# A change to a kernel

A Trainium2 kernel in raw Bass. Each change is traced through the code before it is run; then its result is given, and at the end why.

## The inputs

From the reference program:

~~~python
kernel_name = 'mk_seq_postln_d2_jaxref_r8_18b9cc'
~~~

The reference program's inputs, by name, type and shape:

~~~text
L0_attn_x: float32 [4, 1024, 128]
L0_attn_Mq: float32 [128, 512]
L0_attn_Mk: float32 [128, 512]
L0_attn_Mv: float32 [128, 128]
L0_ffn_q_w: float32 [128, 128]
L0_ffn_q_b: float32 [128]
L0_ffn_k_w: float32 [128, 64]
L0_ffn_k_b: float32 [64]
L0_ffn_v_w: float32 [128, 64]
L0_ffn_v_b: float32 [64]
L0_ffn_o_w: float32 [128, 128]
L0_ffn_o_b: float32 [128]
L0_ffn_router_w: float32 [128, 8]
L0_ffn_router_b: float32 [8]
L0_ffn_w1: float32 [8, 128, 256]
L0_ffn_b1: float32 [8, 256]
L0_ffn_w2: float32 [8, 256, 128]
L0_ffn_b2: float32 [8, 128]
L1_attn_W1: float32 [128, 128]
L1_attn_conv_w: float32 [128, 1, 3]
L1_attn_conv_b: float32 [128]
L1_attn_A: float32 [256]
L1_attn_Wb: float32 [256, 128]
L1_attn_bb: float32 [256]
L1_attn_Wc: float32 [128, 256]
L1_attn_bc: float32 [128]
L1_attn_Wd: float32 [128, 128]
L1_attn_bd: float32 [128]
L1_attn_Wdelta: float32 [256, 128]
L1_attn_bdelta: float32 [256]
L1_attn_W2: float32 [128, 128]
L1_attn_Wlast: float32 [128, 128]
L1_ffn_gate_w: float32 [8, 128]
L1_ffn_gate_b: float32 [8]
L1_ffn_w1: float32 [8, 512, 128]
L1_ffn_b1: float32 [8, 512]
L1_ffn_w2: float32 [8, 128, 512]
L1_ffn_b2: float32 [8, 128]
~~~

## The kernel

This version passes the check below. Parts that the changes do not touch are left out, as marked.

~~~python
from contextlib import ExitStack
import concourse.bass as bass
import numpy as np
from concourse import mybir
F32 = mybir.dt.float32
F32R = mybir.dt.float32r
ACT = mybir.ActivationFunctionType
ALU = mybir.AluOpType
AX = mybir.AxisListType.X
ds = bass.ds
D = 128
B, S = 4, 1024
N = B * S
TILE = 128
TILES = N // TILE
PAD = TILE
TAIL = S
BANK = 512
G = 8
EPS = 1e-5
E = 8
class Core:
    def __init__(self, nc, stack):
        self.nc, self.stack, self.sems = nc, stack, []
    def sb(self, name, shape, dt=F32, stack=None):
        return (stack or self.stack).enter_context(self.nc.sbuf_tensor(name, shape, dt))
    def ps(self, name, shape, stack):
        return stack.enter_context(self.nc.psum_tensor(name, shape, F32))
    def sem(self, name):
        self.sems.append(self.nc.alloc_semaphore(name=name))
        return self.sems[-1]
# ... lines 32 to 37 left out
    sem = core.sem(f"{name}_loaded")
    with nc.Block() as block:
        @block.sync
        def _(sp):
            for dst, src in loads:
                sp.dma_start(dst, src).then_inc(sem, 16)
            sp.wait_ge(sem, 16 * len(loads))
def layer_norm_stage(core, name, src, dst, mean_w, loads=()):
    nc = core.nc
    CH = N // BANK
    CREDIT = 2
# ... lines 49 to 63 left out
        turn = core.sem(f"{name}_turn")
# ... lines 65 to 75 left out
            def _(sp):
                for to, at in loads:
                    sp.dma_start(to, at).then_inc(loaded, 16)
                if loads:
                    sp.wait_ge(loaded, 16 * len(loads))
# ... lines 81 to 137 left out
def values_stage(core, name, xT, w_v, values, width, dve_work):
    nc = core.nc
    PER = BANK // D
    with ExitStack() as st:
        acc = core.ps(f"{name}_acc", [D, 2, PER, D], st)
        done = core.sem(f"{name}_projected")
        copied = core.sem(f"{name}_copied")
        with nc.Block() as block:
            @block.tensor
            def _(pe):
                for c in range(TILES // PER):
                    if c >= 2:
                        pe.wait_ge(copied, c - 1)
                    for t in range(PER):
                        tile = c * PER + t
                        last = nc.tensor.matmul(acc[:, c % 2, t, 0:width], xT[:, PAD + tile * TILE:PAD + (tile + 1) * TILE],
                                                w_v, start=True, stop=True)
                    last.then_inc(done, 1)
            block.vector(dve_work)
            @block.scalar
            def _(act):
                for c in range(TILES // PER):
                    act.wait_ge(done, c + 1)
                    nc.scalar.activation(values[:, c * PER:(c + 1) * PER, :],
                                         acc[:, c % 2, :, 0:width],
                                         ACT.Copy).then_inc(copied, 1)
# ... lines 164 to 180 left out
        copied = core.sem("a_copied")
# ... lines 182 to 188 left out
        y_done = core.sem("a_y_done")
        loaded = core.sem("a_loaded")
        CREDIT = G
# ... lines 192 to 198 left out
            def _(sp):
                for to, at in loads:
                    sp.dma_start(to, at).then_inc(loaded, 16)
                sp.wait_ge(loaded, 16 * len(loads))
# ... lines 203 to 318 left out
KPH = 4
GROUPS = 4
MAX_ROWS = 16
UNITS = S // TILE
BLOCKS_OF = 2 * GROUPS
BLOCKS_ALL = B * BLOCKS_OF
PAIRS = 16
# ... lines 326 to 351 left out
    for part in range(PARTS_OF):
        for kind in kinds:
# ... lines 354 to 361 left out
    CH = N // BANK
# ... lines 363 to 371 left out
        acc = core.ps("ln0_values", [D, 2, BANK], st)
# ... lines 373 to 391 left out
            def _(sp):
                sp.wait_ge(tiles.split_done, 2)
                for g in range(GROUPS):
                    spread_group(sp, tiles, 0, g, (0,), tiles.spread[g])
# ... lines 396 to 514 left out
def second_attention_order(number):
    items, pair, at = [], 0, 0
    n = number % BLOCKS_OF
    first = n % GROUPS == 0
    last = first and number > 0
    for u in range(UNITS):
        half = 0
        for kind in "EMEEMEW" if first and u == 2 else "EMEwEMEw":
# ... lines 523 to 537 left out
        if last and u in (1, 3, 6):
            items.append(("S F  O"[u - 1], None, None))
        if n in (1, 2) and u == 0 and number < BLOCKS_ALL - BLOCKS_OF:
            items.append(("P", n - 1, None))
# ... lines 542 to 548 stand in the diff
    w_group, w_out, values, split_done, spread = tiles.w_group, tiles.w_out, tiles.values, tiles.split_done, tiles.spread
    with ExitStack() as st:
        ring = core.ps("m_ring", [D, 3, BANK], st)
        acc = core.ps("m_acc", [D, BANK], st)
        pairs = core.ps("m_pairs", [D, 2, 2, BANK], st)
# ... lines 554 to 557 left out
        identr = core.sb("m_ident", [D, D], F32R, st)
# ... lines 559 to 564 left out
        ready = core.sem("m_ready")
# ... lines 566 to 568 left out
        ring_taken = core.sem("m_ring_taken")
        pair_full = core.sem("m_pair_full")
        pair_taken = core.sem("m_pair_taken")
# ... lines 572 to 577 left out
        sums_done = core.sem("m_sums_done")
        log_done = core.sem("m_log_done")
# ... lines 580 to 585 stand in the diff
        START = []
        UNIT_AT = {}
        for number, items in enumerate(ORDER):
            START.append(len(KINDS))
            for kind, which, u in items:
# ... lines 591 to 597 stand in the diff
        BY_VECTOR = [sum(kind == "C" for kind in KINDS[:at + 1]) for at in range(len(KINDS))]
        def by_scalar(at):
            return at + 1 - BY_VECTOR[at]
        with nc.Block() as block:
            @block.tensor
            def _(pe):
                def bank(at):
                    if at >= 3:
                        if KINDS[at - 3] == "C":
                            pe.wait_ge(q_ready, BY_VECTOR[at - 3])
                        else:
                            pe.wait_ge(ring_taken, by_scalar(at - 3))
# ... lines 610 to 640 left out
                def weigh(number, u, half):
# ... lines 642 to 660 left out
                def finish(f, o):
                    pe.wait_ge(sums_done, f + 1)
                    nc.tensor.matmul(o, pick, sums[:, f % 2, :], start=True, stop=True).then_inc(ring_full, 1)
# ... lines 664 to 669 stand in the diff
                        pe.wait_ge(ready, 1)
                        columns(0, ring[:, 0, :])
                for number in range(BLOCKS_ALL):
                    at = START[number]
                    for kind, which, u in ORDER[number]:
                        if kind == "M":
# ... lines 676 to 681 stand in the diff
                            o = bank(at)
                            at += 1
                            if kind == "E":
# ... lines 685 to 693 left out
                for u in (UNITS - 2, UNITS - 1):
                    for half in range(2):
# ... lines 696 to 701 stand in the diff
                    if head == HEADS[0] and UNITS * number + u >= SLOTS:
                        act.wait_ge(weighed, UNITS * number + u - SLOTS + 1)
                    nc.scalar.activation(probs[:, u % SLOTS, head, :], ring[:, bank, :], ACT.Exp,
                                         scale=0.5).then_inc(ring_taken, 1)
                def plain_copy(batch, half, bank):
                    act.wait_ge(split_done, 2 * batch - 2 + half + 1)
                    nc.scalar.activation(plain[:, half, :], ring[:, bank, :], ACT.Identity,
                                         bias=w_group[:, D:D + 1]).then_inc(ring_taken, 1)
                def take_sums(f):
                    act.wait_ge(weighed, UNITS * GROUPS * (f + 1))
                    nc.scalar.activation(sums[:, f % 2, :], acc[:, :], ACT.Copy).then_inc(sums_done, 1)
# ... lines 713 to 757 left out
            def _(dve):
# ... lines 759 to 785 left out
                for number in range(BLOCKS_ALL):
                    at = START[number]
                    for kind, which, u in ORDER[number]:
                        if kind == "M":
# ... lines 790 to 792 left out
                            if which == PAIRS - LEAD and number + 1 < BLOCKS_ALL:
                                row_maxima(number + 1)
# ... lines 795 to 800 stand in the diff
                    sp.dma_start(k[1][:, g, :].bitcast(F32), tiles.k_init[:, :].bitcast(F32)).then_inc(odd_set, 16)
                    sp.dma_start(q[1][:, g, :].bitcast(F32), xT[:, PAD + N:PAD + N + S]).then_inc(odd_set, 16)
                sp.wait_ge(odd_set, 16 * 2 * GROUPS)
                for batch in range(1, B):
                    sp.wait_ge(split_done, 2 * batch + 2)
                    for g in range(GROUPS):
                        spread_group(sp, tiles, batch, g, (0, 1), spread[g])
                for g in range(GROUPS):
                    sp.wait_ge(spread[g], SPREADS * (2 * B - 1))
            @block.gpsimd
            def _(pool):
# ... lines 812 to 839 left out
                for number in range(BLOCKS_ALL):
# ... lines 841 to 843 left out
                    if n == 0 and batch:
                        pool.wait_ge(weighed, UNITS * number)
                        stage_values(GROUPS - 1, batch)
                    if n > GROUPS and batch + 1 < B:
                        pool.wait_ge(weighed, UNITS * number)
                        stage_values(n - 1 - GROUPS, batch + 1)
                    if n % GROUPS == 0 and number:
                        normalize(number // GROUPS - 1)
# ... lines 852 to 881 stand in the diff
            return a.unsqueeze(1).broadcast_to(big)
        with nc.Block() as block:
            @block.sync
# ... lines 885 to 917 stand in the diff
                pool.wait_ge(lo_done, len(to_split))
            @block.vector
            def _(dve):
                done = [0]
                def then(instruction):
                    done[0] += 1
                    instruction.then_inc(step, 1)
                    dve.wait_ge(step, done[0])
                def reduce(out, a, op):
                    then(nc.vector.tensor_reduce(out[:, :], a[:, :, :], AX, op))
                def tt(out, a, b, op):
                    then(nc.vector.tensor_tensor(out[:, :, :], a, b, op))
                def pick_first(out, a, m, order):
                    tt(cand, a[:, :, :], wide(m), ALU.is_equal)
# ... lines 932 to 941 stand in the diff
                dve.wait_ge(exped, 1)
# ... lines 943 to 952 left out
                tt(gate, p[:, :, :], first[:, :, :], ALU.mult)
                then(nc.vector.tensor_tensor(m1[:, :], m1[:, :], m2[:, :], ALU.add))
# ... lines 955 to 1115 stand in the diff
def convolution_stage(core, x, w, vecs, xa):
    nc = core.nc
    with ExitStack() as st:
        ps = core.ps("c_ps", [D, 2, 2, BANK], st)
        x1 = core.sb("c_x1", [D, 2, S + 2], F32, st)
        left = core.sb("c_left", [D, 2, S], F32, st)
        both = core.sb("c_both", [D, 2, S], F32, st)
# ... lines 1123 to 1132 left out
            def _(pe):
                for b in range(B):
                    if b >= 2:
                        pe.wait_ge(x1_done, b - 1)
                    for h in range(2):
                        last = nc.tensor.matmul(ps[:, b % 2, h, :], w[:, W1_AT, :],
                                                x[:, b * S + h * BANK:b * S + (h + 1) * BANK], start=True, stop=True)
                    last.then_inc(projected, 1)
# ... lines 1141 to 1179 left out
    CH = N // BANK
# ... lines 1181 to 1183 left out
        def tmp(label):
            return core.sb(f"d_{label}", [D, 4, BANK], F32, st)
# ... lines 1186 to 1311 left out
            def _(pool):
                with pool.Fori(0, CH - 1, 2) as c:
                    for q in range(4):
                        pool.wait_ge(inverse_done, 2 * c + q + 5)
                        pool.wait_ge(poly_done, 2 * P * (c + 2) - 3 + q)
                        pool.wait_ge(z2_done, 2 * c + q + 1)
                        nc.gpsimd.tensor_tensor(z[:, q, :], u[:, q, :], inverse[:, q, :], ALU.mult).then_inc(z_done, 1)
# ... lines 1319 to 1329 left out
        bias = core.sb("o_bias", [D, 1], F32, st)
# ... lines 1331 to 1339 left out
        y_done = core.sem("o_y_done")
        turn = core.sem("o_turn")
        CREDIT = 2
# ... lines 1343 to 1378 left out
            def _(act):
                act.preload_act_table_set("silu_and_others")
                act.sem_inc(res_done, CREDIT)
                with act.Fori(0, B) as b:
                    for h in range(2):
                        act.wait_ge(res_ready, 2 * b + h + 1)
                        act.wait_ge(z_done, 2 * b + h + 1)
                        nc.scalar.activation(res[:, h, :], res_ps[:, h, :], ACT.Silu).then_inc(res_done, 1)
# ... lines 1387 to 1404 left out
                def finish(b):
                    for h in range(2):
                        dve.wait_ge(last_ready, 2 * b + h + 1)
                        dve.wait_ge(x_out_done, 2 * b + h + 1)
                        nc.vector.tensor_tensor(y[:, half_of(b, h)], x_out[:, h, :], last_ps[:, h, :],
                                                ALU.add).then_inc(y_done, 1)
# ... lines 1411 to 1436 left out
SORT_TILES = (N + E * (TILE - 1)) // TILE + 1
SORT_TILES += -SORT_TILES % 4
TABLE = SORT_TILES + 2
PER = BANK // D
U32 = mybir.dt.uint32
I32 = mybir.dt.int32
NEXT = 2
def sort_stage(core, src, turning, router_bias, iota, mean_w, before, resets, starts, zeros, scratch, x_tok, slots,
               tile_expert):
    nc = core.nc
    RING, THREE, WIDTH = 4, 3, D + E
    GROUPS = [range(t, min(t + THREE, TILES)) for t in range(0, TILES, THREE)]
    with ExitStack() as st:
        turned = core.ps("q_turned", [TILE, RING, BANK], st)
        earlier = core.ps("q_earlier", [TILE, 2, TILES, E], st)
        big = [TILE, TILES, E]
        def tmp(label, shape=big, dt=F32):
            return core.sb(f"q_{label}", shape, dt, st)
        x, p, left, cand = tmp("x"), tmp("p"), tmp("left"), tmp("cand")
        first, second, gate, chosen = tmp("first"), tmp("second"), tmp("gate"), tmp("chosen")
        m0, total, inv, m1, m2, r, weight, place = (tmp(n, [TILE, TILES]) for n in (
            "m0", "total", "inv", "m1", "m2", "r", "weight", "place"))
# ... lines 1459 to 1462 left out
        rows = tmp("rows", [TILE, TILES, D])
# ... lines 1464 to 1469 left out
        turned_done = core.sem("q_turned_done")
        copied = core.sem("q_copied")
# ... lines 1472 to 1479 left out
        def row(a):
            return a.unsqueeze(1).broadcast_to(big)
        with nc.Block() as block:
            @block.sync
            def _(sp):
                for c in range(SORT_TILES // 8):
                    sp.dma_start(scratch[c * 8 * TILE:(c + 1) * 8 * TILE, :].rearrange("(t p) d -> p t d", p=TILE),
                                 zeros.rearrange("p (t d) -> p t d", d=D)).then_inc(cleared, 16)
                sp.wait_ge(cleared, 16 * (SORT_TILES // 8))
# ... lines 1489 to 1505 left out
            def _(act):
                for c, tiles in enumerate(GROUPS):
                    act.wait_ge(turned_done, c + 1)
                    nc.scalar.activation(x_tok[:, tiles[0]:tiles[-1] + 1, :],
                                         groups(c, len(tiles))[:, :, 0:D], ACT.Copy).then_inc(copied, 1)
                act.wait_ge(to_exp, 1)
                nc.scalar.activation(p[:, :, :], x[:, :, :], ACT.Exp).then_inc(exped, 1)
# ... lines 1513 to 1515 left out
                def then(instruction):
                    done[0] += 1
                    instruction.then_inc(step, 1)
                    dve.wait_ge(step, done[0])
                def reduce(out, a, op):
                    then(nc.vector.tensor_reduce(out[:, :], a[:, :, :], AX, op))
                def tt(out, a, b, op):
                    then(nc.vector.tensor_tensor(out[:, :, :], a, b, op))
# ... lines 1524 to 1596 left out
def sorted_experts_stage(core, scratch, results, tile_expert, w1, w2, b2, b2_mask, select,
                         ident):
    nc = core.nc
    HIDDEN = w2.shape[2]
    REC = HIDDEN * D + HIDDEN
    LOADS = SORT_TILES // PER
    CREDIT = 2
# ... lines 1604 to 1612 left out
        selectr = core.sb("f_selectr", [D, D], F32R, st)
        turned = core.ps("f_turned", [D, 2, PER, TILE], st)
# ... lines 1615 to 1618 left out
        ready = core.sem("f_ready")
        turned_done = core.sem("f_turned_done")
        xs_done = core.sem("f_xs_done")
        weights_done = core.sem("f_weights_done")
        up_done = core.sem("f_up_done")
        low_done = core.sem("f_low_done")
        high_done = core.sem("f_high_done")
        down_done = core.sem("f_down_done")
        out_done = core.sem("f_out_done")
        stored = core.sem("f_stored")
# ... lines 1629 to 1731 left out
def gather_norm_stage(core, results, slots, x_tok, out):
    nc = core.nc
    CH = TILES // PER
    with ExitStack() as st:
# ... lines 1736 to 1751 left out
        stored = core.sem("g_stored")
# ... lines 1753 to 1756 left out
        with nc.Block() as block:
            @block.gpsimd
            def _(pool):
                for t in range(TILES):
                    nc.gpsimd.indirect_dma_start(fetched[:, t, :], None, results,
                                                 bass.IndirectOffsetOnAxis(ap=slots[:, t:t + 1], axis=0)
                                                 ).then_inc(fetched_in[t // PER], 16)
                for c in range(CH):
                    pool.wait_ge(fetched_in[c], 16 * PER)
# ... lines 1766 to 1782 left out
                def then(instruction):
                    done[0] += 1
                    instruction.then_inc(step, 1)
                    dve.wait_ge(step, done[0])
# ... lines 1787 to 1805 left out
            def _(sp):
                for c in range(CH):
                    sp.wait_ge(normed_done, c + 1)
                    sp.dma_start(out[c * PER * TILE:(c + 1) * PER * TILE, :].rearrange("(t p) d -> p t d", p=TILE),
                                 normed[:, four(c), :]).then_inc(stored, 16)
                sp.wait_ge(stored, 16 * CH)
def build(nc, a, out, scratch, results):
    with ExitStack() as stack:
        core = Core(nc, stack)
        xT = core.sb("xT", [D, PAD + N + TAIL])
        y = core.sb("y", [D, S + N + BANK])
        consts = core.sb("consts_sb", [D, a["consts"].shape[1]])
        bias_out = core.sb("bias_out", [D, 1])
# ... lines 1819 to 1824 stand in the diff
            with ExitStack() as st2:
                w_q = core.sb("w_q", [D, G // 2, TILE], F32, st2)
# ... lines 1827 to 1837 left out
                for g in range(GROUPS):
                    ahead.append((tiles.k[0][:, g, :].bitcast(F32), tiles.k_init[:, :].bitcast(F32)))
                    ahead.append((tiles.q[0][:, g, :].bitcast(F32), xT[:, PAD + N:PAD + N + S]))
# ... lines 1841 to 1867 stand in the diff
            xa = core.sb("s_xa", [D, N], F32, st)
            layer_norm_stage(core, "ln1", tokens_x, tokens_y, mean_w, [(w[:, :, :], a["s_w"]), (vecs[:, :], a["s_vecs"])])
# ... lines 1870 to 1875 left out
        with ExitStack() as st:
            w1 = core.sb("e1_w1", [D, E, 4 * D + 4], F32, st)
            w2 = core.sb("e1_w2", [D, E, 4, D], F32, st)
            b2 = core.sb("e1_b2", [D, E, D], F32, st)
            select = core.sb("e1_select", [D, D], F32, st)
# ... lines 1881 to 1895 left out
    ready = core.sem("prepared")
# ... lines 1897 to 1906 left out
    row = np.arange(D)
# ... lines 1908 to 1914 left out
def layouts(inp):
# ... lines 1916 to 1921 left out
        return np.ascontiguousarray(np.concatenate([w, w], axis=2))
# ... lines 1923 to 1931 left out
    v_init = np.zeros((1, GROUPS, UNITS, HG, 32), np.float32)
# ... lines 1933 to 1943 stand in the diff
    e1 = experts(f["L1_ffn_w1"].transpose(0, 2, 1), f["L1_ffn_b1"], f["L1_ffn_w2"].transpose(0, 2, 1),
                 f["L1_ffn_b2"], 4)
    select = np.zeros((D, E, D), np.float32)
    for e in range(E):
        select[[e, E + e], e, :] = 1.0
    iota = np.broadcast_to(np.concatenate([np.arange(1, E + 1), np.arange(E, 0, -1)]), (D, 2 * E))
    e1_b2 = np.zeros((D, E, D), np.float32)
    e1_b2[0], e1_b2[E] = f["L1_ffn_b2"], f["L1_ffn_b2"]
    row = np.arange(D)
# ... lines 1953 to 1995 left out
    results = nc.dram_tensor("sorted_results", (SORT_TILES * TILE, D), F32).ap()
# ... lines 1997 to 1999 left out
~~~

## The check

Each version is built for the chip and then run in the instruction-level simulator with its race detector on. The run must end, and the outputs must be finite and agree with the reference within bounds. A version can fail by a data race, a semaphore race, a deadlock, NaN or inf, wrong values, a read of memory that it has not written, or a refusal by the build. The simulator fills memory that was never written with NaN and refuses most reads of bytes that still belong to an earlier tile.

## Change 1, to the kernel above

~~~diff
--- before.py
+++ after.py
@@ -542,7 +542,7 @@
         if u == 6 and number + 1 < BLOCKS_ALL:
             items.append(("C", None, None))
     return items
-def second_attention_stage(core, xT, tiles, pick, ident, bias_out, mla):
+def second_attention_stage(core, xT, tiles, pick, ident, bias_out, mla, router, logits):
     nc = core.nc
     SLOTS = 4
     k, q, v_aug, plain, high, low = tiles.k, tiles.q, tiles.v_aug, tiles.plain, tiles.high, tiles.low
@@ -580,6 +580,8 @@
         inverse_done = core.sem("m_inverse_done")
         ao_done = core.sem("m_ao_done")
         turn = core.sem("m_turn")
+        routed = core.sem("m_routed")
+        logits_done = core.sem("m_logits_done")
         ORDER = [second_attention_order(number) for number in range(BLOCKS_ALL)]
         IN_RING = "EPCFO"
         KINDS = ["C"]
@@ -591,7 +593,7 @@
                 if kind in IN_RING:
                     if kind == "E":
                         UNIT_AT[number, u] = len(KINDS)
-                    elif kind in "PF":
+                    elif kind in "PFO":
                         UNIT_AT[number, kind] = len(KINDS)
                     KINDS.append(kind)
         KINDS += ["F", "O"]
@@ -664,6 +666,15 @@
                 def put_out(f, o):
                     pe.wait_ge(ao_done, f + 1)
                     nc.tensor.matmul(o, w_out[:, :], ao[:, :], start=True, stop=True).then_inc(ring_full, 1)
+                def route(f):
+                    stored = UNIT_AT[GROUPS * (f + 1), "O"] if f + 1 < BLOCKS_ALL // GROUPS else len(KINDS) - 1
+                    pe.wait_ge(ring_taken, by_scalar(stored))
+                    if f == 0:
+                        pe.wait_ge(pair_taken, PAIRS * BLOCKS_ALL)
+                    for t in range(4 * f, 4 * f + 4):
+                        last = nc.tensor.matmul(pairs[:, 0, t // (TILES - 4), t * E:(t + 1) * E], mla[:, S + t * TILE:S + (t + 1) * TILE],
+                                                router[:, 0:E], start=True, stop=True)
+                    last.then_inc(routed, 1)
                 for pair in range(PAIRS + LEAD):
                     largest(pair)
                     if pair == PAIRS + 3:
@@ -676,6 +687,8 @@
                             pair = PAIRS * (number + 1) + LEAD + which
                             if pair < PAIRS * BLOCKS_ALL:
                                 largest(pair)
+                            elif number == BLOCKS_ALL - 1 and which % 2 == 1 and which // 2 < BLOCKS_ALL // GROUPS - 1:
+                                route(which // 2)
                         elif kind == "W":
                             weigh(number, which, u)
                         elif kind in IN_RING:
@@ -696,6 +709,7 @@
                         weigh(BLOCKS_ALL - 1, u, half)
                 finish(BLOCKS_ALL // GROUPS - 1, bank(len(KINDS) - 2))
                 put_out(BLOCKS_ALL // GROUPS - 1, bank(len(KINDS) - 1))
+                route(BLOCKS_ALL // GROUPS - 1)
             @block.scalar
             def _(act):
                 def exponential(number, head, u, bank):
@@ -795,6 +809,13 @@
                         elif kind == "C":
                             add_columns(number + 1, at % 3, at + 1)
                         at += kind in IN_RING
+                for first, last in ((0, TILES - 4), (TILES - 4, TILES)):
+                    dve.wait_ge(routed, last // 4)
+                    nc.vector.tensor_tensor(logits[:, first:last, :],
+                                            pairs[:, 0, first // (TILES - 4), first * E:last * E].rearrange("p (t e) -> p t e", e=E),
+                                            router[:, E:2 * E].unsqueeze(1).broadcast_to([TILE, last - first, E]),
+                                            ALU.add).then_inc(logits_done, 1)
+                dve.wait_ge(logits_done, 2)
             @block.sync
             def _(sp):
                 for g in range(GROUPS):
@@ -852,30 +873,25 @@
                     if number + 1 < BLOCKS_ALL:
                         largest(number + 1)
                 normalize(BLOCKS_ALL // GROUPS - 1)
-def routing_stage(core, name, src, w_router, router_bias, iota, ident, gate_rows, loads,
-                  to_split):
+def routing_stage(core, name, x, iota, ident, rows, gate_dram, written, loads, to_split, x_in, x_parts, x_ready):
     nc = core.nc
     with ExitStack() as st:
-        logits = core.ps(f"{name}_logits", [TILE, TILES, E], st)
-        turned = core.ps(f"{name}_turned", [D, 2, BANK], st)
+        whole = core.ps(f"{name}_whole", [D, 2, BANK], st)
         big = [TILE, TILES, E]
         def tmp(label, shape=big, dt=F32):
             return core.sb(f"{name}_{label}", shape, dt, st)
-        identr = tmp("identr", [D, D], F32R)
-        x, p, left, cand = tmp("x"), tmp("p"), tmp("left"), tmp("cand")
+        p, left, cand = tmp("p"), tmp("left"), tmp("cand")
         first, second, gate = tmp("first"), tmp("second"), tmp("gate")
         m0, total, inv, m1, m2, r = (tmp(n, [TILE, TILES]) for n in ("m0", "total", "inv", "m1", "m2", "r"))
-        parts = tmp("parts", [TILE, TILES, 2 * E], F32R)
-        routed = core.sem(f"{name}_routed")
         step = core.sem(f"{name}_step")
         to_exp = core.sem(f"{name}_to_exp")
         exped = core.sem(f"{name}_exped")
-        parts_done = core.sem(f"{name}_parts_done")
-        turned_done = core.sem(f"{name}_turned_done")
-        copied = core.sem(f"{name}_copied")
         loaded = core.sem(f"{name}_loaded")
         hi_done = core.sem(f"{name}_hi_done")
         lo_done = core.sem(f"{name}_lo_done")
+        gate_done = core.sem(f"{name}_gate_done")
+        whole_done = core.sem(f"{name}_whole_done")
+        whole_copied = core.sem(f"{name}_whole_copied")
         def wide(a):
             return a[:, :].unsqueeze(2).broadcast_to(big)
         def row(a):
@@ -885,33 +901,39 @@
             def _(sp):
                 for to, at in loads:
                     sp.dma_start(to, at).then_inc(loaded, 16)
+                for c in range(TILES // 4):
+                    sp.wait_ge(whole_copied, c + 1)
+                    sp.dma_start(gate_dram[:, c * BANK:(c + 1) * BANK],
+                                 rows[:, c * BANK:(c + 1) * BANK]).then_inc(written[c], 16)
                 sp.wait_ge(loaded, 16 * len(loads))
             @block.tensor
             def _(pe):
-                for t in range(TILES):
-                    last = nc.tensor.matmul(logits[:, t, :], src[:, t * TILE:(t + 1) * TILE], w_router,
-                                            start=True, stop=True)
-                last.then_inc(routed, 1)
-                pe.wait_ge(parts_done, 1)
+                pe.wait_ge(gate_done, 1)
                 for c in range(TILES // 4):
                     if c >= 2:
-                        pe.wait_ge(copied, c - 1)
+                        pe.wait_ge(whole_copied, c - 1)
                     for t in range(4):
-                        last = nc.tensor.matmul(turned[0:2 * E, c % 2, t * TILE:(t + 1) * TILE],
-                                                parts[:, 4 * c + t, :], identr[:, :], start=True, stop=True)
-                    last.then_inc(turned_done, 1)
+                        last = nc.tensor.matmul(whole[0:E, c % 2, t * TILE:(t + 1) * TILE],
+                                                gate[:, 4 * c + t, :], ident, start=True, stop=True)
+                    last.then_inc(whole_done, 1)
             @block.scalar
             def _(act):
                 act.wait_ge(to_exp, 1)
                 nc.scalar.activation(p[:, :, :], x[:, :, :], ACT.Exp).then_inc(exped, 1)
+                act.preload_act_table_set("gelu_and_others")
+                nc.scalar.activation(x_parts[:, 0, 0, :], x_in[:, 0:BANK], ACT.Copy).then_inc(x_ready, 1)
                 for c in range(TILES // 4):
-                    act.wait_ge(turned_done, c + 1)
-                    nc.scalar.activation(gate_rows[0:2 * E, c * BANK:(c + 1) * BANK], turned[0:2 * E, c % 2, :],
-                                         ACT.Copy).then_inc(copied, 1)
+                    act.wait_ge(whole_done, c + 1)
+                    nc.scalar.activation(rows[:, c * BANK:(c + 1) * BANK], whole[0:E, c % 2, :],
+                                         ACT.Copy).then_inc(whole_copied, 1)
             @block.gpsimd
             def _(pool):
                 pool.wait_ge(loaded, 16 * len(loads))
                 for n, (weights, hi, lo) in enumerate(to_split):
+                    if n == 1:
+                        pool.wait_ge(x_ready, 1)
+                        nc.gpsimd.tensor_tensor(x_parts[:, 1, 0, :], x_in[:, 0:BANK], x_parts[:, 0, 0, :].bitcast(F32),
+                                                ALU.subtract).then_inc(x_ready, 1)
                     nc.gpsimd.tensor_copy(hi, weights).then_inc(hi_done, 1)
                     pool.wait_ge(hi_done, n + 1)
                     nc.gpsimd.tensor_tensor(lo, weights, hi.bitcast(F32), ALU.subtract).then_inc(lo_done, 1)
@@ -932,10 +954,6 @@
                     tt(cand, cand[:, :, :], row(order), ALU.mult)
                     reduce(r, cand, ALU.max)
                     tt(out, cand[:, :, :], wide(r), ALU.is_equal)
-                then(nc.vector.tensor_copy(identr[:, :], ident))
-                then(nc.vector.memset(gate_rows[:, :].bitcast(F32), 0.0))
-                dve.wait_ge(routed, 1)
-                tt(x, logits[:, :, :], row(router_bias), ALU.add)
                 reduce(m0, x, ALU.max)
                 then(nc.vector.tensor_tensor(x[:, :, :], x[:, :, :], wide(m0), ALU.subtract))
                 dve.sem_inc(to_exp, 1)
@@ -955,161 +973,147 @@
                 then(nc.vector.tensor_scalar(m1[:, :], m1[:, :], 1e-8, None, ALU.add))
                 then(nc.vector.reciprocal(inv[:, :], m1[:, :]))
                 tt(gate, gate[:, :, :], wide(inv), ALU.mult)
-                then(nc.vector.tensor_copy(parts[:, :, 0:E], gate[:, :, :]))
-                nc.vector.tensor_tensor(parts[:, :, E:2 * E], gate[:, :, :], parts[:, :, 0:E].bitcast(F32),
-                                        ALU.subtract).then_inc(parts_done, 1)
-def experts_stage(core, x_in, w1, b1, w2, b2, select, gate_rows, blocks, residual, scale, y):
+                dve.sem_inc(gate_done, 1)
+def experts_stage(core, x_in, w1, b1, w2, b2, gates, rows, gate_dram, written, x_parts, x_ready, blocks, residual, scale, y):
     nc = core.nc
     U = E * blocks
-    R = 4
     CH = N // BANK
-    CREDIT = U
-    FINISH = 4
-    LAG = 3
+    UNITS = CH * U
+    R = 6
+    HI_LATE = 2
+    LAG = 5
     PARTS = ((0, 0), (0, 1), (1, 0))
     with ExitStack() as st:
         up = core.ps("e_up", [D, R, BANK], st)
-        gate = core.ps("e_gate", [D, 2, BANK], st)
         acc = core.ps("e_acc", [D, 2, BANK], st)
-        x_parts = core.sb("e_x_parts", [D, 2, 2, BANK], F32R, st)
-        hidden = core.sb("e_hidden", [D, R, BANK], F32, st)
         gated = core.sb("e_gated", [D, R, BANK], F32, st)
         g_parts = core.sb("e_g_parts", [D, 2, R, BANK], F32R, st)
         partial = core.sb("e_partial", [D, BANK], F32, st)
-        selectr = core.sb("e_selectr", [D, E, D], F32R, st)
-        ready = core.sem("e_ready")
+        gate_in = [core.sem(f"e_gate_in{n}") for n in range(2 * E)]
         x_hi_done = core.sem("e_x_hi_done")
         x_done = core.sem("e_x_done")
-        gate_full = core.sem("e_gate_full")
         up_done = core.sem("e_up_done")
         act_done = core.sem("e_act_done")
         gated_done = core.sem("e_gated_done")
         hi_done = core.sem("e_hi_done")
         lo_done = core.sem("e_lo_done")
+        lo_by_vector = core.sem("e_lo_by_vector")
         down_done = core.sem("e_down_done")
         acc_done = core.sem("e_acc_done")
-        partial_done = core.sem("e_partial_done")
+        taken = core.sem("e_taken")
         y_done = core.sem("e_y_done")
-        turn = core.sem("e_turn")
         def tokens_of(c):
-            return slice(c * BANK, (c + 1) * BANK) if isinstance(c, int) else ds(c * BANK, BANK)
+            return slice(c * BANK, (c + 1) * BANK)
+        def place(n):
+            c, u = divmod(n, U)
+            e, f = divmod(u, blocks)
+            return c, u, e, f
         with nc.Block() as block:
+            @block.sync
+            def _(sp):
+                for c in range(CH):
+                    sp.wait_ge(written[c], 16)
+                    for e in range(E):
+                        if c >= 2:
+                            sp.wait_ge(gated_done, (c - 2) * U + (e + 1) * blocks)
+                        sp.dma_start(gates[:, c % 2, e, :],
+                                     gate_dram[e:e + 1, c * BANK:(c + 1) * BANK].partition_broadcast(D)).then_inc(
+                                         gate_in[(c * E + e) % (2 * E)], 16)
             @block.tensor
             def _(pe):
-                pe.wait_ge(ready, 1)
-                pe.sem_inc(down_done, CREDIT)
-                def chunk_of(c, p, after=True):
-                    def spread_gate(e):
-                        pe.wait_ge(gated_done, CREDIT + c * U + (e - 1) * blocks)
-                        nc.tensor.matmul(gate[:, e % 2, :], selectr[:, e, :], gate_rows[:, tokens_of(c)],
-                                         start=True, stop=True).then_inc(gate_full, 1)
-                    pe.wait_ge(x_done, c + 1)
-                    for u in range(U):
-                        e, f = divmod(u, blocks)
-                        if f == 0:
-                            spread_gate(e)
-                        pe.wait_ge(act_done, CREDIT + c * U + u - R + 1)
-                        for n, (of_w, of_x) in enumerate(PARTS):
-                            last = nc.tensor.matmul(up[:, u % R, :], w1[of_w][:, e, f, :], x_parts[:, of_x, p, :],
-                                                    start=(n == 0), stop=(n == len(PARTS) - 1))
-                        last.then_inc(up_done, 1)
-                        if u >= LAG:
-                            down(c, p, u - LAG)
-                        elif after:
-                            down(c - 1, 1 - p, U - LAG + u)
-                def down(c, p, u):
-                    e, f = divmod(u, blocks)
-                    pe.wait_ge(lo_done, CREDIT + c * U + u + 1)
-                    if u == 0:
-                        pe.wait_ge(partial_done, c + 1)
-                    for n, (of_w, of_g) in enumerate(PARTS):
-                        last = nc.tensor.matmul(acc[:, p, :], w2[of_w][:, e, f, :], g_parts[:, of_g, u % R, :],
-                                                start=(u == 0 and n == 0), stop=False)
+                def rise(n):
+                    c, u, e, f = place(n)
+                    if n == 0:
+                        pe.wait_ge(x_ready, 2)
+                    elif u == 0:
+                        pe.wait_ge(x_done, c)
+                    if n >= R:
+                        pe.wait_ge(gated_done, n - R + 1)
+                    for m, (of_w, of_x) in enumerate(PARTS):
+                        last = nc.tensor.matmul(up[:, n % R, :], w1[of_w][:, e, f, :], x_parts[:, of_x, c % 2, :],
+                                                start=(m == 0), stop=(m == len(PARTS) - 1))
+                    last.then_inc(up_done, 1)
+                def down(n):
+                    c, u, e, f = place(n)
+                    pe.wait_ge(lo_done, n + 1)
+                    if u == 0 and c >= 2:
+                        pe.wait_ge(taken, c - 1)
+                    for m, (of_w, of_g) in enumerate(PARTS):
+                        last = nc.tensor.matmul(acc[:, c % 2, :], w2[of_w][:, e, f, :], g_parts[:, of_g, n % R, :],
+                                                start=(u == 0 and m == 0), stop=False)
                     last.then_inc(down_done, 1)
                     if u == U - 1:
-                        for part in range(2):
-                            last = nc.tensor.matmul(acc[:, p, :], b2[part], gate_rows[:, tokens_of(c)], start=False,
-                                                    stop=(part == 1))
-                        last.then_inc(acc_done, 1)
-                chunk_of(0, 0, after=False)
-                with pe.Fori(1, CH - 2, 2) as c:
-                    chunk_of(c, 1)
-                    chunk_of(c + 1, 0)
-                chunk_of(CH - 1, 1)
-                for u in range(U - LAG, U):
-                    down(CH - 1, 1, u)
+                        nc.tensor.matmul(acc[:, c % 2, :], b2, rows[:, tokens_of(c)], start=False,
+                                         stop=True).then_inc(acc_done, 1)
+                for n in range(UNITS + LAG):
+                    if n < UNITS:
+                        rise(n)
+                    if n >= LAG:
+                        down(n - LAG)
             @block.scalar
             def _(act):
-                act.preload_act_table_set("gelu_and_others")
-                act.sem_inc(act_done, CREDIT)
-                with act.Fori(0, CH) as c:
-                    for u in range(U):
-                        e, f = divmod(u, blocks)
-                        act.wait_ge(up_done, c * U + u + 1)
-                        act.wait_ge(gated_done, CREDIT + c * U + u - R + 1)
-                        nc.scalar.activation(hidden[:, u % R, :], up[:, u % R, :], ACT.Gelu,
-                                             bias=b1[:, e * blocks + f:e * blocks + f + 1]).then_inc(act_done, 1)
+                def gelu(n):
+                    c, u, e, f = place(n)
+                    act.wait_ge(up_done, n + 1)
+                    nc.scalar.activation(up[:, n % R, :], up[:, n % R, :], ACT.Gelu,
+                                         bias=b1[:, e * blocks + f:e * blocks + f + 1]).then_inc(act_done, 1)
+                def high_part(n):
+                    act.wait_ge(gated_done, n + 1)
+                    if n >= R:
+                        act.wait_ge(down_done, n - R + 1)
+                    nc.scalar.activation(g_parts[:, 0, n % R, :], gated[:, n % R, :], ACT.Copy).then_inc(hi_done, 1)
+                def high_x(c):
+                    if c >= 2:
+                        act.wait_ge(up_done, (c - 1) * U)
+                    nc.scalar.activation(x_parts[:, 0, c % 2, :], x_in[:, tokens_of(c)], ACT.Copy).then_inc(x_hi_done, 1)
+                for n in range(UNITS + HI_LATE):
+                    if n < UNITS:
+                        gelu(n)
+                    if n >= HI_LATE:
+                        high_part(n - HI_LATE)
+                    if n % U == 6 and n // U + 1 < CH:
+                        high_x(n // U + 1)
             @block.vector
             def _(dve):
-                def split_x(chunk, p, n):
-                    nc.vector.tensor_scalar(x_parts[:, 0, p, :], x_in[:, chunk], 1.0, None, ALU.mult).then_inc(x_hi_done, 1)
-                    dve.wait_ge(x_hi_done, n + 1)
-                    nc.vector.tensor_tensor(x_parts[:, 1, p, :], x_in[:, chunk], x_parts[:, 0, p, :].bitcast(F32),
-                                            ALU.subtract).then_inc(x_done, 1)
-                nc.vector.tensor_copy(selectr[:, :, :], select).then_inc(ready, 1)
-                split_x(slice(0, BANK), 0, 0)
-                dve.sem_inc(gated_done, CREDIT)
-                dve.sem_inc(hi_done, CREDIT)
-                dve.sem_inc(partial_done, 2)
-                def finish(c, p):
+                def weigh(n):
+                    c, u, e, f = place(n)
+                    if f == 0:
+                        dve.wait_ge(gate_in[(c * E + e) % (2 * E)], 16 * (c // 2 + 1))
+                    dve.wait_ge(act_done, n + 1)
+                    if n >= R:
+                        dve.wait_ge(lo_done, n - R + 1)
+                        dve.wait_ge(hi_done, n - R + 1)
+                    nc.vector.tensor_tensor(gated[:, n % R, :], up[:, n % R, :], gates[:, c % 2, e, :],
+                                            ALU.mult).then_inc(gated_done, 1)
+                def finish(c):
                     dve.wait_ge(acc_done, c + 1)
-                    dve.wait_ge(y_done, c + 1)
-                    nc.vector.scalar_tensor_tensor(out=partial[:, :], in0=acc[:, p, :], scalar=scale,
+                    if c:
+                        dve.wait_ge(y_done, c)
+                    nc.vector.scalar_tensor_tensor(out=partial[:, :], in0=acc[:, c % 2, :], scalar=scale,
                                                    in1=residual[:, tokens_of(c)], op0=ALU.mult,
-                                                   op1=ALU.add).then_inc(partial_done, 1)
-                def chunk_of(c, p, after=True):
-                    for u in range(U):
-                        e, f = divmod(u, blocks)
-                        if f == 0:
-                            dve.wait_ge(gate_full, c * E + e + 1)
-                        dve.wait_ge(act_done, CREDIT + c * U + u + 1)
-                        dve.wait_ge(lo_done, CREDIT + c * U + u - R + 1)
-                        nc.vector.tensor_tensor(gated[:, u % R, :], hidden[:, u % R, :], gate[:, e % 2, :],
-                                                ALU.mult).then_inc(gated_done, 1)
-                        dve.wait_ge(gated_done, CREDIT + c * U + u + 1)
-                        dve.wait_ge(down_done, CREDIT + c * U + u - R + 1)
-                        nc.vector.tensor_scalar(g_parts[:, 0, u % R, :], gated[:, u % R, :], 1.0, None,
-                                                ALU.mult).then_inc(hi_done, 1)
-                        if u == U // 2:
-                            split_x(tokens_of(c + 1), 1 - p, c + 1)
-                        if u == FINISH and after:
-                            finish(c - 1, 1 - p)
-                chunk_of(0, 0, after=False)
-                with dve.Fori(1, CH - 2, 2) as c:
-                    chunk_of(c, 1)
-                    chunk_of(c + 1, 0)
-                chunk_of(CH - 1, 1)
-                finish(CH - 1, 1)
+                                                   op1=ALU.add).then_inc(taken, 1)
+                    dve.wait_ge(taken, c + 1)
+                    nc.vector.tensor_tensor(y[:, tokens_of(c)], partial[:, :], residual[:, tokens_of(c)],
+                                            ALU.add).then_inc(y_done, 1)
+                for n in range(UNITS + U):
+                    if n < UNITS:
+                        weigh(n)
+                    if n % U == 8 and n >= U:
+                        finish(n // U - 1)
             @block.gpsimd
             def _(pool):
-                pool.sem_inc(lo_done, CREDIT)
-                pool.sem_inc(y_done, 1)
-                def finish(c):
-                    pool.wait_ge(partial_done, c + 3)
-                    pool.sem_inc(turn, 1)
-                    nc.gpsimd.tensor_tensor(y[:, tokens_of(c)], partial[:, :], residual[:, tokens_of(c)],
-                                            ALU.add).then_inc(y_done, 1)
-                def chunk_of(c, after=True):
-                    for u in range(U):
-                        pool.wait_ge(hi_done, CREDIT + c * U + u + 1)
-                        nc.gpsimd.tensor_tensor(g_parts[:, 1, u % R, :], gated[:, u % R, :],
-                                                g_parts[:, 0, u % R, :].bitcast(F32), ALU.subtract).then_inc(lo_done, 1)
-                        if u == FINISH + 1 and after:
-                            finish(c - 1)
-                chunk_of(0, after=False)
-                with pool.Fori(1, CH) as c:
-                    chunk_of(c)
-                finish(CH - 1)
+                def low_x(c):
+                    pool.wait_ge(x_hi_done, c)
+                    nc.gpsimd.tensor_tensor(x_parts[:, 1, c % 2, :], x_in[:, tokens_of(c)],
+                                            x_parts[:, 0, c % 2, :].bitcast(F32), ALU.subtract).then_inc(x_done, 1)
+                def low_part(n):
+                    pool.wait_ge(hi_done, n + 1)
+                    nc.gpsimd.tensor_tensor(g_parts[:, 1, n % R, :], gated[:, n % R, :],
+                                            g_parts[:, 0, n % R, :].bitcast(F32), ALU.subtract).then_inc(lo_done, 1)
+                for n in range(UNITS):
+                    low_part(n)
+                    if n % U == 9 and n // U + 1 < CH:
+                        low_x(n // U + 1)
 CONV_W, CONV_B, A_COL, BB_COL, BDELTA_COL, BC_COL, BD_COL, VECS = 0, 3, 4, 6, 8, 10, 11, 12
 W1_AT, WDELTA_AT, WB_AT, WC_AT, WD_AT, W2_AT, WLAST_AT, BLOCKS = 0, 1, 3, 5, 7, 8, 9, 10
 LOG1P = (2.0, 0.66666322, 0.40024595, 0.27965158, 0.28157778)
@@ -1819,6 +1823,7 @@
         router0 = core.sb("router0", [D, 2 * E])
         turn_and_route = core.sb("turn_and_route", [D, D + 2 * E])
         iota = core.sb("iota_sb", [D, 2 * E])
+        logits = core.sb("logits", [TILE, TILES, E])
         mean_w, ident, pick = consts[:, 128:256], consts[:, 256:384], consts[:, 384:512]
         with ExitStack() as st:
             tiles = SecondTiles(core, st)
@@ -1841,27 +1846,31 @@
                 first_attention_stage(core, xT, y, w_q, w_k, values, ahead)
             tiles.add(core, st)
             entry_stage(core, y[:, S:S + N], xT[:, PAD:PAD + N], mean_w, tiles, bias_out[:, :])
-            second_attention_stage(core, xT, tiles, pick, ident, bias_out[:, :], y)
+            second_attention_stage(core, xT, tiles, pick, ident, bias_out[:, :], y, router0, logits)
         core.recycle_sems()
         tokens_x, tokens_y = xT[:, PAD:PAD + N], y[:, S:S + N]
         with ExitStack() as st:
-            w1 = core.sb("e0_w1", [D, E, 2, D], F32, st)
-            w2 = core.sb("e0_w2", [D, E, 2, D], F32, st)
             b1 = core.sb("e0_b1", [D, 2 * E], F32, st)
-            b2 = core.sb("e0_b2", [D, D], F32, st)
-            select = core.sb("e0_select", [D, E, D], F32, st)
-            gates = core.sb("e0_gates", [D, N], F32R, st)
-            loads = [(w1[:, :, :, :], a["e0_w1"]), (w2[:, :, :, :], a["e0_w2"]), (b2[:, :], a["e0_b2"]),
-                     (b1[:, :], a["e0_b1"]), (select[:, :, :], a["select"])]
+            b2 = core.sb("e0_b2", [E, D], F32, st)
+            rows = core.sb("e0_rows", [E, N], F32, st)
+            gates = core.sb("e0_gates", [D, 2, E, BANK], F32, st)
+            x_parts = core.sb("e_x_parts", [D, 2, 2, BANK], F32R, st)
+            x_ready = core.sem("e0_x_ready")
+            written = [core.sem(f"e0_written{c}") for c in range(N // BANK)]
+            gate_dram = results[0:E * N // D, :].rearrange("(e r) d -> e (r d)", e=E)
             w1_parts = [core.sb(f"e0_w1_part{n}", [D, E, 2, D], F32R, st) for n in range(2)]
             w2_parts = [core.sb(f"e0_w2_part{n}", [D, E, 2, D], F32R, st) for n in range(2)]
-            b2_parts = [core.sb(f"e0_b2_part{n}", [D, D], F32R, st)[:, :] for n in range(2)]
-            to_split = [(whole[:, :, :, :], parts[0][:, :, :, :], parts[1][:, :, :, :])
-                        for whole, parts in ((w1, w1_parts), (w2, w2_parts))] + [(b2[:, :], *b2_parts)]
-            routing_stage(core, "r0", tokens_y, router0[:, 0:E], router0[:, E:2 * E], iota, ident, gates, loads,
-                          to_split)
-            experts_stage(core, y[:, S:], w1_parts, b1, w2_parts, b2_parts, select[:, :, :], gates, 2, tokens_x, 0.3,
-                          tokens_x)
+            with ExitStack() as st2:
+                w1 = core.sb("e0_w1", [D, E, 2, D], F32, st2)
+                w2 = core.sb("e0_w2", [D, E, 2, D], F32, st2)
+                loads = [(w1[:, :, :, :], a["e0_w1"]), (w2[:, :, :, :], a["e0_w2"]), (b2[:, :], a["e0_b2"]),
+                         (b1[:, :], a["e0_b1"])]
+                to_split = [(whole[:, :, :, :], parts[0][:, :, :, :], parts[1][:, :, :, :])
+                            for whole, parts in ((w1, w1_parts), (w2, w2_parts))]
+                routing_stage(core, "r0", logits, iota, ident, rows, gate_dram, written, loads, to_split, tokens_y,
+                              x_parts, x_ready)
+            experts_stage(core, y[:, S:], w1_parts, b1, w2_parts, b2[:, :], gates, rows, gate_dram, written, x_parts,
+                          x_ready, 2, tokens_x, 0.3, tokens_x)
         with ExitStack() as st:
             w = core.sb("s_w", [D, BLOCKS, D], F32, st)
             vecs = core.sb("s_vecs", [D, VECS], F32, st)
@@ -1933,11 +1942,9 @@
     for g in range(GROUPS):
         v_init[:, g, :, :, 2 * KPH * g + KPH] = 1.0
     def experts(w1, b1, w2, b2, blocks):
-        twice = np.zeros((D, D), np.float32)
-        twice[0:E], twice[E:2 * E] = b2, b2
         return (np.ascontiguousarray(w1.reshape(E, D, blocks, D).transpose(1, 0, 2, 3)),
                 np.ascontiguousarray(b1.reshape(E * blocks, D).T),
-                np.ascontiguousarray(w2.reshape(E, blocks, D, D).transpose(2, 0, 1, 3)), twice)
+                np.ascontiguousarray(w2.reshape(E, blocks, D, D).transpose(2, 0, 1, 3)), np.ascontiguousarray(b2))
     def router(w, b):
         return np.ascontiguousarray(np.concatenate([w, np.broadcast_to(b, (D, E))], axis=1))
     e0 = experts(f["L0_ffn_w1"], f["L0_ffn_b1"], f["L0_ffn_w2"], f["L0_ffn_b2"], 2)
~~~

### Trace

1. Hunks in order.
- The attention signature gains `router, logits`.
- New semaphores `m_routed` and `m_logits_done`; `UNIT_AT` also records kind "O".
- PE gains `route(f)`: four matmuls into `pairs[:, 0, t // (TILES - 4), ...]`, called at odd M items of the last block and once at the end.
- DVE gains two adds from `pairs` to `logits`.
- `routing_stage` loses its logits matmuls. It turns `gate` into `whole` (2 banks), copies it to `rows`, and stores to `gate_dram` with `written[c]`. It also splits x chunk 0 (`x_parts`, `x_ready`).
- `experts_stage` is unrolled: `up` 6 banks, `acc` 2, gates broadcast by DMA (`gate_in`, 16 semaphores), Gelu in place in PSUM, high parts on ACT, low parts on Pool, finish on DVE.
- `build`: `logits` allocated outside; `e0_b2` is `[E, D]`; `w1`/`w2` move to `st2`. Layout: `experts` returns plain `b2`.

2. `route` keys. For f = 0..6, `UNIT_AT[GROUPS * (f + 1), "O"]` asks for numbers 4, 8, ..., 28. `last = first and number > 0` holds there, and `"S F  O"[u - 1]` gives "O" at u = 6. For f = 7 the index is `len(KINDS) - 1`, the appended "O". Every key exists.

3. Does `route` read `mla` before it is stored? `by_scalar(at)` is `at + 1 - BY_VECTOR[at]`, the number of ACT-taken ring items through `at`. `pe.wait_ge(ring_taken, by_scalar(stored))` therefore waits for the ACT instruction that takes that "O". The instruction that writes `mla` is left out. Taking "O" is ACT's ring work, and the old stage read the same `y[:, S + t * TILE ...]`, so the source address agrees: tiles 4f..4f+3 are 512 tokens.

4. Can `pairs` still hold live maxima? Banks: ring 3, acc 1, pairs 4, eight in all. At number 31, `pair = 512 + LEAD + which`, so no `largest` runs and the `elif` is taken. Odd `which` 1..13 gives f = 0..6, and the closing call gives f = 7. f = 0 waits `pair_taken` >= 16 * 32 = 512. DVE calls `row_maxima(number + 1)` at `which == PAIRS - LEAD`, so block 31's pairs are consumed within DVE's number 30, needing nothing from PE's number 31. The lines that increment `pair_taken` are left out. No cycle appears.

5. PE against DVE on the logits bank. Tiles 0..27 go to bank (0,0), columns 0..223; tiles 28..31 go to bank (0,1), columns 224..255. The first add waits `routed` >= 7 and reads 0:224 of bank (0,0) while route(7) can only write bank (0,1). The second waits 8 and reads `pairs[:, 0, 1, 224:256]`. The banks differ, so no collision. Each matmul is its own `start=True, stop=True`; by the Trainium skill's PSUM page `first_mm` clears bits, not data, so earlier columns of the bank survive. One PSUM input plus SBUF `router` is legal on VectorE.

6. `router0` is now read earlier. The old `routing_stage` loads never contained it, and the printed lines from the attention call to `routing_stage` show no load. Its load therefore precedes `second_attention_stage` in the code or sits in a left-out stage before it.

7. Routing. `x` is `logits`, written in the previous block with `dve.wait_ge(logits_done, 2)`. The removed `routed` wait is replaced by that. `gate` is complete when `dve.sem_inc(gate_done, 1)` runs, because `tt` goes through `then`, which waits. `whole[0:E, c % 2, ...]` has lhsT [128, 8] and rhs `ident` [128, 128], both fp32. Its reuse waits `whole_copied >= c - 1`, which covers chunk c - 2. `identr` and the memset have no printed reader left: `rows` is only 8 partitions and is fully written.

8. Chunk 0 of x. ACT copies high and increments `x_ready` to 1. Pool, at n = 1 of two splits, waits 1, writes low and makes it 2. PE waits 2. Value 2 needs both increments and Pool's wait can only be met by ACT's, so no ambiguity. ACT reaches the copy after Exp, which needs DVE only.

9. DRAM gates. `results[0:256]` as `(e r) d -> e (r d)` gives r = 32 and rows of 32 * 128 = 4096 = N. `written[c]` is one semaphore per chunk, waited at 16 before the broadcast read. `rows` lives in `st`, so freeing `st2` touches no transfer in flight; the loads of `w1`/`w2` are waited, and so is `lo_done`.

10. `gate_in`. Index (8c + e) % 16 is shared by chunks c and c + 2. The DMA for c + 2 is issued after `gated_done >= c * U + (e + 1) * 2`, whose weighs already waited the earlier 16. So no two transfers of one semaphore overlap, and `16 * (c // 2 + 1)` matches (c = 7: 64). The same wait frees the slot.

11. Expert ring with R = 6, U = 16, UNITS = 128. rise(6) waits `gated_done` 1, so bank 0 has been read by weigh(0). Gelu(6) follows `up_done` 7. weigh(6) waits `lo_done` 1 and `hi_done` 1, both readers of `gated` slot 0. high_part(6) waits `down_done` 1. low_part(6) has only `hi_done` 7: is its slot still read by down(0)? No, ACT raised that count only after `down_done` 1.

12. Cycle test. down(n - 5) at PE trip n needs high_part(n - 5), issued at ACT trip n - 3 after gelu(n - 3), whose rise came earlier. high_part(m) needs down(m - 6), at PE trip m - 1, before rise(m + 2). For m = 127, ACT trip 129 runs only the high part, and PE drains to trip 132. finish(0) at DVE trip 24 needs down(15), PE trip 20; finish(7) falls at n = 136 < 144.

13. x chunks: high_x(2) at ACT trip 22 waits `up_done` 16, all of chunk 0. low_x(2) waits `x_hi_done` 2; rise(32) waits `x_done` 2. Pool reaches low_x(2) after low_part(25), before anything needing rise(32). Middle and last chunks (c = 7, trip 102) follow the same counts.

14. Accumulator: chunk 2's first down waits `taken` 1, raised by finish(0). The bias matmul, K = 8, joins the group before `acc_done`. `partial` is guarded by `y_done`; y and `residual` are the same columns of `xT`, while `x_in` is `y`, so nothing else reads them.

15. PSUM in experts is 6 + 2 = 8 banks. Expert-stage SBUF is near 130 KiB with about 43 KiB for `xT` and `y`, clear of 208 KiB. `e1` discards nothing visible: `e1_b2` is built separately.

16. Forecast: no fault follows from the printed lines. The riskiest new access is `route` into `pairs`, closed by `pe.wait_ge(pair_taken, PAIRS * BLOCKS_ALL)`; the remaining doubts are unseen lines and the shape that `partition_broadcast` yields from a [1, 512] row. A pass is expected.

Verdict before the run: it passes the check (chance of passing: 80 in 100).

### Result

The version passed the check. It also gave the right result on a Trainium2 chip.

## Why change 1 passed

A near version failed with a data race:

~~~text
PsumBankConflict: PSUM bank conflict (core 0): PE WRITE(m_pairs) and the earlier DVE READ(m_pairs) both use PSUM bank 4, partitions 0-31, and nothing orders them: the earlier instruction is DVE instruction #1151 and engine PE is only synchronized with DVE instructions through #1150.
Prior Instruction I-12002 : DVE TensorTensor wait:S[m_routed]>=7 out=[dt.float32@logits_set:[[256, 128], [1, 224]]] in=[dt.float32@m_pairs_set:[[2048, 128], [1, 224]], dt.float32@router0_set+8:[[16, 128], [0, 28], [1, 8]]] op=AluOpType.add  update:S[m_logits_done]++1
[cut]
~~~

From that version to this one:

~~~diff
--- before.py
+++ after.py
@@ -673,5 +673,5 @@
                         pe.wait_ge(pair_taken, PAIRS * BLOCKS_ALL)
                     for t in range(4 * f, 4 * f + 4):
-                        last = nc.tensor.matmul(pairs[:, 0, 0, t * E:(t + 1) * E], mla[:, S + t * TILE:S + (t + 1) * TILE],
+                        last = nc.tensor.matmul(pairs[:, 0, t // (TILES - 4), t * E:(t + 1) * E], mla[:, S + t * TILE:S + (t + 1) * TILE],
                                                 router[:, 0:E], start=True, stop=True)
                     last.then_inc(routed, 1)
@@ -813,5 +813,5 @@
                     dve.wait_ge(routed, last // 4)
                     nc.vector.tensor_tensor(logits[:, first:last, :],
-                                            pairs[:, 0, 0, first * E:last * E].rearrange("p (t e) -> p t e", e=E),
+                                            pairs[:, 0, first // (TILES - 4), first * E:last * E].rearrange("p (t e) -> p t e", e=E),
                                             router[:, E:2 * E].unsqueeze(1).broadcast_to([TILE, last - first, E]),
                                             ALU.add).then_inc(logits_done, 1)
~~~

The easiest place to break is `pairs`, which `route` reuses for the router's sums. DVE's first add needs only `dve.wait_ge(routed, last // 4)`, that is 7, so PE may still be heading for `route(7)`. No printed line makes that last `route` wait for the add: it waits on `ring_taken`, and only `f == 0` adds `pair_taken`.

In the near version every tile went to `pairs[:, 0, 0, ...]`. Its message names DVE's read with `wait:S[m_routed]>=7`, 224 columns, in bank 4, and a PE write to `m_pairs` there, synchronized only through #1150. The PE instruction is cut; likely it is a matmul of `route(7)`, tiles 28 to 31. Its columns, 224 to 255, are disjoint from the read's 0 to 223, yet the bank is the same.

The passing version writes `t // (TILES - 4)`: 0 for tiles 0 to 27, 1 for 28 to 31. The late write now lands in the next bank, and DVE's second add reads it only after `routed` 8. The deciding rule is the skill's PSUM page: two engines on one bank and quadrant collide even at disjoint columns; the message applies it. Different banks need no order. The older maxima in both banks are covered by `pe.wait_ge(pair_taken, PAIRS * BLOCKS_ALL)`.

The trace in hindsight. The forecast was right. Step 5 decided it: first add over 0:224 of one bank, `route(7)` confined to the other. Its counts hold: 28 × 8 = 224, last tiles 224 to 255, waits 7 and 8. Step 16 names `pair_taken` as the closing line for `route` into `pairs`; that covers the old maxima, while the near run shows the bank split is what guards the adds. Steps 3, 4 and 6 rested on left-out lines: who writes `mla`, who raises `pair_taken`, and where `router0` is loaded. The pass settles these for the simulator, and the right result on a chip agrees with it; the doubt about `partition_broadcast` is settled too.

To carry over. When a PSUM tile is reused for results that one engine still writes while another already reads the finished part, check banks rather than columns: where the two share a quadrant, the late write needs its own bank or a wait on the reader.
